# Ordering of the constant set-up writes on the GpSimd queue ahead of the main loop

A Trainium2 kernel in raw Bass, reviewed for correctness before it was run.

## The reference

~~~python
import numpy as np
import jax
import jax.numpy as jnp
def _softmax(x, axis=-1):
    return jax.nn.softmax(x, axis=axis)
def _gelu(x):
    return jax.nn.gelu(x, approximate=True)
def _silu(x):
    return jax.nn.silu(x)
def _sigmoid(x):
    return jax.nn.sigmoid(x)
def _layernorm(x, axis=-1, eps=1e-05):
    m = jnp.mean(x, axis=axis, keepdims=True)
    v = jnp.var(x, axis=axis, keepdims=True)
    return (x - m) / jnp.sqrt(v + eps)
def _scatter_add(tgt, idx, src, axis=0):
    return tgt.at[idx].add(src)
def _segment_sum(src, seg, n):
    return jax.ops.segment_sum(src, seg, n)
kernel_name = 'mk_xattn_ffn_d2_seqx_r4_319758'
def setup_inputs(seed: int=0):
    np.random.seed(seed)
    _w = jnp.asarray
    def _rec_inputs():
        import jax
        import jax.numpy as jnp
        _rk = jax.random.key(seed)
        x = -0.0002928 + 1 * jax.random.normal(jax.random.fold_in(_rk, 1), (32, 256, 256), jnp.float32)
        _lenS = 256 - jax.random.randint(jax.random.fold_in(_rk, 7), (32,), 0, max(1, 256 // 4) + 1, jnp.int32)
        _lenS2 = 256 - jax.random.randint(jax.random.fold_in(_rk, 8), (32,), 0, max(1, 256 // 4) + 1, jnp.int32)
        _ctx_1024P = jax.random.normal(jax.random.fold_in(_rk, 11), (32, 16, 256), jnp.float32)
        _ctx_1024c = jax.random.dirichlet(jax.random.fold_in(_rk, 511), 0.3 * jnp.ones((16,), jnp.float32), (32, 256))
        _ctx_1024t = jnp.einsum('bsk,bkd->bsd', _ctx_1024c, _ctx_1024P)
        _ctx_1024t = _ctx_1024t * jax.lax.rsqrt(jnp.mean(jnp.square(_ctx_1024t)) + 1e-12) * 0.953939
        ctx_1024 = -1.39393e-06 + 0.999914 * (_ctx_1024t + 0.3 * jax.random.normal(jax.random.fold_in(_rk, 611), (32, 256, 256), jnp.float32))
        return (x, ctx_1024)
    x, ctx_1024 = _rec_inputs()
    def _L0_xattn_setup():
        import jax, jax.numpy as jnp
        import numpy as np
        D_MODEL = 256
        NUM_HEADS = 16
        HEAD_DIM = D_MODEL // NUM_HEADS
        key = jax.random.key(seed)
        ks = jax.random.split(key, 11)
        B, T, S = (2, 512, 512)
        s = 1.0 / np.sqrt(D_MODEL)
        return {'query': jax.random.normal(ks[0], (B, T, D_MODEL), jnp.float32), 'key': jax.random.normal(ks[1], (B, S, D_MODEL), jnp.float32), 'value': jax.random.normal(ks[2], (B, S, D_MODEL), jnp.float32), 'Wq': jax.random.normal(ks[3], (D_MODEL, D_MODEL), jnp.float32) * s, 'bq': jnp.zeros((D_MODEL,), jnp.float32), 'Wk': jax.random.normal(ks[4], (D_MODEL, D_MODEL), jnp.float32) * s, 'bk': jnp.zeros((D_MODEL,), jnp.float32), 'Wv': jax.random.normal(ks[5], (D_MODEL, D_MODEL), jnp.float32) * s, 'bv': jnp.zeros((D_MODEL,), jnp.float32), 'Wo': jax.random.normal(ks[6], (D_MODEL, D_MODEL), jnp.float32) * s, 'bo': jnp.zeros((D_MODEL,), jnp.float32)}
    _L0_xattn_all = _L0_xattn_setup()
    _L0_xattn_in = {k: v for k, v in _L0_xattn_all.items() if k in ('Wq', 'bq', 'Wk', 'bk', 'Wv', 'bv', 'Wo', 'bo')}
    del _L0_xattn_all
    def _L0_ffn_setup():
        import jax, jax.numpy as jnp
        import numpy as np
        TAU = 1.0
        K_ROUTE = 3
        EPS = 1e-08
        def _route_combine_weights(x_addr, U, k, tau):
            z = x_addr @ U.T
            topv, topi = jax.lax.top_k(z, k)
            w = jax.nn.softmax(topv / (tau + EPS), axis=1)
            N, L = z.shape
            rows = jnp.arange(N)[:, None]
            return jnp.zeros((N, L), z.dtype).at[rows, topi].add(w)
        def _mixture(inp, C, W):
            L = W.shape[0]
            y = jnp.zeros((inp.shape[0], W.shape[1]), inp.dtype)
            for e in range(L):
                y = y + C[:, e:e + 1] * (inp @ W[e].T)
            return y
        key = jax.random.key(seed)
        ks = jax.random.split(key, 8)
        B, T, D_in, H, D_out, L, d_addr = (8, 2048, 256, 256, 256, 12, 64)
        def unit_rows(k, L_, d_):
            U = jax.random.normal(k, (L_, d_), dtype=jnp.float32)
            U = U - U.mean(axis=1, keepdims=True)
            return U / (jnp.linalg.norm(U, axis=1, keepdims=True) + EPS)
        def norm_tape(k, shape):
            W = jax.random.normal(k, shape, dtype=jnp.float32)
            n = jnp.sqrt(jnp.sum(W * W, axis=tuple(range(1, W.ndim)), keepdims=True)) + 1e-12
            return W / n
        x = jax.random.normal(ks[0], (B, T, D_in), dtype=jnp.float32)
        P_w = jax.random.normal(ks[1], (d_addr, D_in), dtype=jnp.float32) / np.sqrt(D_in)
        U1 = unit_rows(ks[2], L, d_addr)
        U2 = unit_rows(ks[3], L, d_addr)
        U3 = unit_rows(ks[4], L, d_addr)
        W1 = norm_tape(ks[5], (L, H, D_in))
        W2 = norm_tape(ks[6], (L, D_out, H))
        b2 = norm_tape(ks[7], (L, D_out))
        return {'x': x, 'P_w': P_w, 'U1': U1, 'U2': U2, 'U3': U3, 'W1': W1, 'W2': W2, 'b2': b2}
    _L0_ffn_all = _L0_ffn_setup()
    _L0_ffn_in = {k: v for k, v in _L0_ffn_all.items() if k in ('P_w', 'U1', 'U2', 'U3', 'W1', 'W2', 'b2')}
    del _L0_ffn_all
    def _L1_xattn_setup():
        import jax, jax.numpy as jnp
        import numpy as np
        NUM_HEADS = 16
        key = jax.random.key(seed)
        kq, kk, kv = jax.random.split(key, 3)
        B, S, DIM = (2, 512, 256)
        q = jax.random.normal(kq, (B, S, DIM), dtype=jnp.float32)
        k = jax.random.normal(kk, (B, S, DIM), dtype=jnp.float32)
        v = jax.random.normal(kv, (B, S, DIM), dtype=jnp.float32)
        return {'q': q, 'k': k, 'v': v}
    _L1_xattn_all = _L1_xattn_setup()
    _L1_xattn_in = {k: v for k, v in _L1_xattn_all.items() if k in ()}
    del _L1_xattn_all
    def _L1_ffn_setup():
        import jax, jax.numpy as jnp
        import numpy as np
        B, S, D = (1, 512, 256)
        E, K, F = (64, 8, 192)
        SF = 192
        C = 128
        ROUTED_SCALE = 1.0
        def _moe_forward(x, router_w, w_gate, w_up, w_down, ws_gate_up, ws_down):
            T = x.shape[0]
            logits = x.astype(jnp.float32) @ router_w.T
            probs = jax.nn.softmax(logits, axis=-1)
            topk_w, topk_ids = jax.lax.top_k(probs, K)
            topk_w = topk_w / jnp.sum(topk_w, axis=-1, keepdims=True)
            topk_w = topk_w.astype(x.dtype)
            N = T * K
            flat_e = topk_ids.reshape(-1)
            flat_w = topk_w.reshape(-1)
            tok = jnp.arange(N) // K
            onehot = flat_e[:, None] == jnp.arange(E)[None, :]
            pos = jnp.cumsum(onehot, axis=0)[jnp.arange(N), flat_e] - 1
            valid = pos < C
            idx = jnp.where(valid, flat_e * C + pos, E * C)
            x_buf = jnp.zeros((E * C + 1, x.shape[1]), x.dtype).at[idx].set(x[tok])
            xb = x_buf[:E * C].reshape(E, C, -1)
            g = jnp.einsum('ecd,edf->ecf', xb, w_gate)
            u = jnp.einsum('ecd,edf->ecf', xb, w_up)
            h = jax.nn.silu(g) * u
            y = jnp.einsum('ecf,efd->ecd', h, w_down).reshape(E * C, -1)
            safe = jnp.where(valid, idx, 0)
            contrib = y[safe] * (flat_w * valid.astype(flat_w.dtype))[:, None]
            routed = jax.ops.segment_sum(contrib, tok, num_segments=T)
            routed = routed * ROUTED_SCALE
            gu = x @ ws_gate_up
            sg, su = (gu[:, :SF], gu[:, SF:])
            shared = jax.nn.silu(sg) * su @ ws_down
            return routed + shared
        key = jax.random.key(seed)
        ks = jax.random.split(key, 7)
        w = 0.02
        return {'hidden_states': jax.random.normal(ks[0], (B, S, D), jnp.float32), 'router_w': jax.random.normal(ks[1], (E, D), jnp.float32) * w, 'w_gate': jax.random.normal(ks[2], (E, D, F), jnp.float32) * w, 'w_up': jax.random.normal(ks[3], (E, D, F), jnp.float32) * w, 'w_down': jax.random.normal(ks[4], (E, F, D), jnp.float32) * w, 'ws_gate_up': jax.random.normal(ks[5], (D, 2 * SF), jnp.float32) * w, 'ws_down': jax.random.normal(ks[6], (SF, D), jnp.float32) * w}
    _L1_ffn_all = _L1_ffn_setup()
    _L1_ffn_in = {k: v for k, v in _L1_ffn_all.items() if k in ('router_w', 'w_gate', 'w_up', 'w_down', 'ws_gate_up', 'ws_down')}
    del _L1_ffn_all
    return {'x': x, 'ctx_1024': ctx_1024, 'L0_xattn_Wq': _L0_xattn_in['Wq'], 'L0_xattn_bq': _L0_xattn_in['bq'], 'L0_xattn_Wk': _L0_xattn_in['Wk'], 'L0_xattn_bk': _L0_xattn_in['bk'], 'L0_xattn_Wv': _L0_xattn_in['Wv'], 'L0_xattn_bv': _L0_xattn_in['bv'], 'L0_xattn_Wo': _L0_xattn_in['Wo'], 'L0_xattn_bo': _L0_xattn_in['bo'], 'L0_ffn_P_w': _L0_ffn_in['P_w'], 'L0_ffn_U1': _L0_ffn_in['U1'], 'L0_ffn_U2': _L0_ffn_in['U2'], 'L0_ffn_U3': _L0_ffn_in['U3'], 'L0_ffn_W1': _L0_ffn_in['W1'], 'L0_ffn_W2': _L0_ffn_in['W2'], 'L0_ffn_b2': _L0_ffn_in['b2'], 'L1_ffn_router_w': _L1_ffn_in['router_w'], 'L1_ffn_w_gate': _L1_ffn_in['w_gate'], 'L1_ffn_w_up': _L1_ffn_in['w_up'], 'L1_ffn_w_down': _L1_ffn_in['w_down'], 'L1_ffn_ws_gate_up': _L1_ffn_in['ws_gate_up'], 'L1_ffn_ws_down': _L1_ffn_in['ws_down']}
def reference(x, ctx_1024, L0_xattn_Wq, L0_xattn_bq, L0_xattn_Wk, L0_xattn_bk, L0_xattn_Wv, L0_xattn_bv, L0_xattn_Wo, L0_xattn_bo, L0_ffn_P_w, L0_ffn_U1, L0_ffn_U2, L0_ffn_U3, L0_ffn_W1, L0_ffn_W2, L0_ffn_b2, L1_ffn_router_w, L1_ffn_w_gate, L1_ffn_w_up, L1_ffn_w_down, L1_ffn_ws_gate_up, L1_ffn_ws_down):
    import jax
    import jax.numpy as jnp
    def _L0_xattn_ref(query, key, value, Wq, bq, Wk, bk, Wv, bv, Wo, bo):
        import jax, jax.numpy as jnp
        import numpy as np
        D_MODEL = 256
        NUM_HEADS = 16
        HEAD_DIM = D_MODEL // NUM_HEADS
        B, T, _ = query.shape
        S = key.shape[1]
        q = query @ Wq.T + bq
        k = key @ Wk.T + bk
        v = value @ Wv.T + bv
        q = q.reshape(B, T, NUM_HEADS, HEAD_DIM).transpose(0, 2, 1, 3)
        k = k.reshape(B, S, NUM_HEADS, HEAD_DIM).transpose(0, 2, 1, 3)
        v = v.reshape(B, S, NUM_HEADS, HEAD_DIM).transpose(0, 2, 1, 3)
        scale = 1.0 / jnp.sqrt(jnp.asarray(HEAD_DIM, q.dtype))
        scores = jnp.einsum('bhtd,bhsd->bhts', q, k) * scale
        attn = jax.nn.softmax(scores, axis=-1)
        ctx = jnp.einsum('bhts,bhsd->bhtd', attn, v)
        ctx = ctx.transpose(0, 2, 1, 3).reshape(B, T, D_MODEL)
        return ctx @ Wo.T + bo
    def _L0_ffn_ref(x, P_w, U1, U2, U3, W1, W2, b2):
        import jax, jax.numpy as jnp
        import numpy as np
        TAU = 1.0
        K_ROUTE = 3
        EPS = 1e-08
        def _route_combine_weights(x_addr, U, k, tau):
            z = x_addr @ U.T
            topv, topi = jax.lax.top_k(z, k)
            w = jax.nn.softmax(topv / (tau + EPS), axis=1)
            N, L = z.shape
            rows = jnp.arange(N)[:, None]
            return jnp.zeros((N, L), z.dtype).at[rows, topi].add(w)
        def _mixture(inp, C, W):
            L = W.shape[0]
            y = jnp.zeros((inp.shape[0], W.shape[1]), inp.dtype)
            for e in range(L):
                y = y + C[:, e:e + 1] * (inp @ W[e].T)
            return y
        B, T, D = x.shape
        xf = x.reshape(B * T, D)
        xa = xf @ P_w.T
        C1 = _route_combine_weights(xa, U1, K_ROUTE, TAU)
        C2 = _route_combine_weights(xa, U2, K_ROUTE, TAU)
        C3 = _route_combine_weights(xa, U3, K_ROUTE, TAU)
        h = jax.nn.gelu(_mixture(xf, C1, W1), approximate=False)
        y = _mixture(h, C2, W2) + C3 @ b2
        return y.reshape(B, T, -1)
    def _L1_xattn_ref(q, k, v):
        import jax, jax.numpy as jnp
        import numpy as np
        NUM_HEADS = 16
        B, S, dim = q.shape
        H = NUM_HEADS
        D = dim // H
        scale = D ** (-0.5)
        qh = q.reshape(B, S, H, D) * scale
        kh = k.reshape(B, S, H, D)
        vh = v.reshape(B, S, H, D)
        scores = jnp.einsum('bqhd,bkhd->bhqk', qh, kh)
        weights = jax.nn.softmax(scores, axis=-1)
        out = jnp.einsum('bhqk,bkhd->bqhd', weights, vh)
        return out.reshape(B, S, dim)
    def _L1_ffn_ref(hidden_states, router_w, w_gate, w_up, w_down, ws_gate_up, ws_down):
        import jax, jax.numpy as jnp
        import numpy as np
        B, S, D = (1, 512, 256)
        E, K, F = (64, 8, 192)
        SF = 192
        C = 128
        ROUTED_SCALE = 1.0
        def _moe_forward(x, router_w, w_gate, w_up, w_down, ws_gate_up, ws_down):
            T = x.shape[0]
            logits = x.astype(jnp.float32) @ router_w.T
            probs = jax.nn.softmax(logits, axis=-1)
            topk_w, topk_ids = jax.lax.top_k(probs, K)
            topk_w = topk_w / jnp.sum(topk_w, axis=-1, keepdims=True)
            topk_w = topk_w.astype(x.dtype)
            N = T * K
            flat_e = topk_ids.reshape(-1)
            flat_w = topk_w.reshape(-1)
            tok = jnp.arange(N) // K
            onehot = flat_e[:, None] == jnp.arange(E)[None, :]
            pos = jnp.cumsum(onehot, axis=0)[jnp.arange(N), flat_e] - 1
            valid = pos < C
            idx = jnp.where(valid, flat_e * C + pos, E * C)
            x_buf = jnp.zeros((E * C + 1, x.shape[1]), x.dtype).at[idx].set(x[tok])
            xb = x_buf[:E * C].reshape(E, C, -1)
            g = jnp.einsum('ecd,edf->ecf', xb, w_gate)
            u = jnp.einsum('ecd,edf->ecf', xb, w_up)
            h = jax.nn.silu(g) * u
            y = jnp.einsum('ecf,efd->ecd', h, w_down).reshape(E * C, -1)
            safe = jnp.where(valid, idx, 0)
            contrib = y[safe] * (flat_w * valid.astype(flat_w.dtype))[:, None]
            routed = jax.ops.segment_sum(contrib, tok, num_segments=T)
            routed = routed * ROUTED_SCALE
            gu = x @ ws_gate_up
            sg, su = (gu[:, :SF], gu[:, SF:])
            shared = jax.nn.silu(sg) * su @ ws_down
            return routed + shared
        b, s, d = hidden_states.shape
        x = hidden_states.reshape(-1, d)
        out = _moe_forward(x, router_w, w_gate, w_up, w_down, ws_gate_up, ws_down)
        return out.reshape(b, s, d)
    x = x + _L0_xattn_ref(_layernorm(x, axis=-1), ctx_1024, ctx_1024, L0_xattn_Wq, L0_xattn_bq, L0_xattn_Wk, L0_xattn_bk, L0_xattn_Wv, L0_xattn_bv, L0_xattn_Wo, L0_xattn_bo)
    x = x + _L0_ffn_ref(_layernorm(x, axis=-1), L0_ffn_P_w, L0_ffn_U1, L0_ffn_U2, L0_ffn_U3, L0_ffn_W1, L0_ffn_W2, L0_ffn_b2)
    x = x + _L1_xattn_ref(_layernorm(x, axis=-1), ctx_1024, ctx_1024)
    x = x + _L1_ffn_ref(_layernorm(x, axis=-1), L1_ffn_router_w, L1_ffn_w_gate, L1_ffn_w_up, L1_ffn_w_down, L1_ffn_ws_gate_up, L1_ffn_ws_down)
    return x
_drawn_inputs = setup_inputs
def setup_inputs(seed=0):
    import zlib
    import numpy as np
    out = dict(_drawn_inputs(seed))
    spreads = {'L0_xattn_bq': (0.0, 0.409),
     'L0_xattn_bk': (0.0, 0.8),
     'L0_xattn_bv': (0.0, 0.1),
     'L0_xattn_bo': (0.0, 0.1)}
    factors = {'L0_ffn_U1': 8.0,
     'L0_ffn_U2': 8.0,
     'L0_ffn_W1': 8.0,
     'L0_ffn_W2': 8.0,
     'L1_ffn_router_w': 8.0,
     'L1_ffn_w_gate': 8.0,
     'L1_ffn_w_up': 8.0,
     'L1_ffn_w_down': 8.0,
     'L1_ffn_ws_gate_up': 5.553,
     'L1_ffn_ws_down': 5.561}
    for name, (base, spread) in spreads.items():
        noise = np.random.default_rng([zlib.crc32(name.encode()), seed]).standard_normal(out[name].shape)
        drawn = base * np.exp(spread * noise) if base else spread * noise
        out[name] = jnp.asarray(drawn.astype(out[name].dtype))
    for name, factor in factors.items():
        out[name] = (out[name] * factor).astype(out[name].dtype)
    return out
~~~

## The kernel before

This version failed with a data race:

~~~text
RaceCondition: Serialization hazard (Pool instruction with Q7 core 0 writing SBUF partitions 32-47 then Pool instruction with Q7 core 2 writing SBUF partitions 32-47): the earlier instruction is Pool instruction #18 and engine Pool is only synchronized with Pool instructions through #16 when the current instruction issues; two Q7 cores both reading, or both writing, the same 16 SBUF partitions at the same time can corrupt data and hang the Pool engine (seen on trn2 hardware). Make the Pool engine wait for the earlier instruction's completion before it issues the current one.
Earlier instruction:
I-3683 :  PL Memset out=[dt.float32@low2_set+32:[[1, 1], [1, 1]]] mode=Const constant=0  update:S[pool_own]++1
Current instruction:
I-3686 :  PL Memset out=[dt.float32@ones_set:[[256, 128], [1, 256]]] mode=Const constant=1065353216  update:S[pool_own]++1
~~~

Parts that the change does not touch are left out, as marked.

~~~python
from contextlib import ExitStack
import numpy as np
import concourse.bass as bass
from concourse import mybir
F32 = mybir.dt.float32
F32R = mybir.dt.float32r
BF16 = mybir.dt.bfloat16
U32 = mybir.dt.uint32
ALU = mybir.AluOpType
ACT = mybir.ActivationFunctionType
AX_X = mybir.AxisListType.X
P = 128
EPS = 1e-5
SENTINEL = -1.0e30
TAKEN = -3.0e30
EMPTIED = 8
class Queue:
    def __init__(self, engine):
        self.e, self.met = engine, {}
    def wait_ge(self, sem, value):
        if value > self.met.get(sem.name, 0):
            self.met[sem.name] = value
# ... lines 23 to 142 left out
def build(nc, x_in, ctx_in, ctxT_in, wqT_in, wkvT_in, woT_in, bq_in, bkv_in, bo_in, pw_in, uT_in,
          w1T_in, w2T_in, b2_in, rT_in, wg_in, wu_in, wd_in, wsgu_in, wsd_in, out_pad):
    NB, S, D = x_in.shape
    T = NB * S
    TILES = S // P
    DT = D // P
    H, HD = 16, D // 16
    PAIRS = H // 2
    HP = PAIRS // 2
    ROWS = P // 2
    L = w1T_in.shape[1]
    KR = 3
    NE = rT_in.shape[2]
    CAP = 128
    FH = wg_in.shape[2]
    FC = FH // 2
    ROW = D + NE + 1
    SLOTS = NE * CAP
    NXB = 5
    NU = 4
    K1, K2 = 3 * HD, 3 * HD + 2
    HB, HQ = 32, 4
    TERMS = ((0, 0), (1, 0), (0, 1))
    order = list(pieces(NB, L, NE))
    slots_dram = nc.dram_tensor("expert_slots", (SLOTS, ROW), F32, kind="Internal").ap()
    ctx = ExitStack()
    with ctx:
        def sb(name, shape, dt=F32):
            return ctx.enter_context(nc.sbuf_tensor(name, list(shape), dt))
        def ps(name):
            return ctx.enter_context(nc.psum_tensor(name, [P, 512], F32))
        def sem(name):
            return ctx.enter_context(nc.semaphore(name))
# ... lines 176 to 202 left out
        X = [x_mem[:, i] for i in range(NXB)]
# ... lines 204 to 257 left out
        NW, NX, NY = 3, 4, 3
        WGU = 2 * DT * FH
# ... lines 260 to 273 left out
        q_dram = nc.dram_tensor("q_parts", (2 * NB, 2, D, S), F32, kind="Internal").ap()
        k_dram = nc.dram_tensor("k_parts", (2, NB, 2, D, S), F32, kind="Internal").ap()
# ... lines 276 to 283 left out
        c_scat = sem("dispatch")
        c_gu, c_down = sems("gate_up_in", NW), sems("down_in", NW)
        c_er = sems("expert_rows", NX)
        p_const = sem("pool_const")
        p_c, p_pow, p_v, p_xc, p_mask = (sem(f"pool_{n}") for n in ("ctx_lo", "pow", "v", "xc", "mask"))
        a_id, a_g, a_w, a_b = sem("act_ident"), sem("act_g"), sem("act_w"), sem("act_b")
        a_c, a_qt, a_k, a_q, a_ot, a_rt, a_ht, a_dt, a_ex = (
            sem(f"act_{n}") for n in ("ctx_hi", "qt_hi", "k_hi", "q_hi", "ot_hi", "rt_hi", "ht_hi", "dt", "ex"))
        a_mT, a_e, a_out = (sem(f"act_{n}") for n in ("mT", "exp", "out"))
        a_z, a_gelu, a_c3, a_p, a_th, a_silu = (
            sem(f"act_{n}") for n in ("zexp", "gelu", "c3", "pexp", "tanh", "silu"))
        t_g, t_kp, t_vp, t_qt, t_q, t_ot, t_o, t_rt, t_z, t_mix, t_c3, t_b2, t_ht = (
            sem(f"pe_{n}") for n in ("g", "k", "v", "qt", "q", "ot", "o", "rt", "z", "mix", "c3", "b2", "ht"))
        t_dt, t_lg, t_pos, t_gate, t_up, t_dn, t_et, t_eg, t_ed = (
            sem(f"pe_{n}") for n in ("dt", "logits", "pos", "gate", "up", "down", "e_turn", "e_gate", "e_down"))
        t_s1, t_mx, t_s2, t_av, t_out = (sem(f"pe_{n}") for n in ("s1", "mx", "s2", "av", "out"))
        v_zero, v_g, v_w, v_b = sem("dve_zero"), sem("dve_g"), sem("dve_w"), sem("dve_b")
        v_seq = sem("dve_seq")
        v_ve, v_norm = sem("dve_veps"), sem("dve_norm")
        v_k, v_v, v_qt, v_q, v_ot, v_xo, v_rt, v_z, v_zd, v_C, v_mix, v_b2, v_ht = (
            sem(f"dve_{n}") for n in ("k", "v", "qt", "q", "ot", "xo", "rt", "z", "zd", "C", "mix", "b2", "ht"))
        v_ld, v_mask, v_row, v_cnt, v_idx, v_h1, v_h2, v_xd, v_id, v_eh, v_ey = (
            sem(f"dve_{n}") for n in ("ldiff", "mask", "row", "cnt", "idx", "h1", "h2", "xd", "id", "eh", "ey"))
        v_max, v_nm, v_co = (sem(f"dve_{n}") for n in ("max", "nm", "co"))
        kv_srcs = [(wq, wqT_in, DT * D), (wkv, wkvT_in, DT * 2 * D), (wo, woT_in, DT * D)]
        chunks = [([w[:, :, :].rearrange("p a b -> p (a b)") for w in ws], src.rearrange("p a b -> p (a b)"), n)
                  for ws, src, n in kv_srcs]
        for n, src in ((0, w1T_in), (1, w2T_in)):
            for l in range(0, L, 2):
                chunks.append(([w[:, l:l + 2, :, :].rearrange("p l a b -> p (l a b)") for w in wmix[n]],
                               src[:, l:l + 2, :, :].rearrange("p l a b -> p (l a b)"), 2 * DT * D))
        FIRST = len(kv_srcs)
        CHUNKS = len(chunks)
        HALVES = 4 * NB
        ln_of = {(p[2], p[3]): p[1] for p in order if p[0] == "ln1"}
        def out_rows(b):
            return out_pad[b * S:(b + 1) * S, :].rearrange("(t p) d -> p t d", p=P)
        def x_count(b):
            return 16 * (b // 2 + 1)
        def twice(v):
            return v.rearrange("(a d) -> a d", a=1).broadcast_to([2, D])
        def bias(rows, i):
            return rows[32 * i:32 * i + 2, :]
        def row_block(buf, k, r0, rows):
            return buf[ROWS * k + r0:ROWS * k + r0 + rows, :, :].bitcast(F32)
        def heads_of(src, h, k):
            return src[h * P:(h + 1) * P, :].rearrange("(n k r) s -> k r n s", k=2, r=HD)[k]
        def sync_program(sp):
            for i, src in enumerate((bq_in, bkv_in[0:D], bkv_in[D:2 * D], bo_in)):
                sp.e.dma_start(bias(b_raw, i), twice(src)).then_inc(c_w, 16)
            for dst, src in ((b2[:, :], b2_in), (pw[:, :], pw_in), (uT[:, :], uT_in), (rT[:, :, :], rT_in),
                             (wsgu[:, :, :], wsgu_in), (wsd[:, :, :], wsd_in)):
                sp.e.dma_start(dst, src).then_inc(c_w, 16)
            def load_chunk(c):
                if c >= 2:
                    sp.wait_ge(v_w, c - 1)
                sp.e.dma_start(stage[c % 2][:, 0:chunks[c][2]], chunks[c][1]).then_inc(c_stage[c % 2], 16)
            for c in range(FIRST):
                load_chunk(c)
            emptied = 0
            slots = slots_dram.rearrange("(e c) f -> c e f", c=CAP)
            for what, *a in order:
                if what == "load_x":
                    b, = a
                    if b >= NXB - 2:
                        sp.wait_ge(v_w, CHUNKS)
                    if b >= NXB:
                        sp.wait_ge(c_out[(b - NXB) % 2], 16 * ((b - NXB) // 2 + 1))
                    sp.e.dma_start(X[b % NXB][:, :, :], x_in[b].rearrange("(t p) d -> p t d", p=P)).then_inc(
                        c_x[b % 2], 16)
                elif what == "load_ctx":
                    b, = a
                    sp.wait_ge(p_c, b)
                    sp.wait_ge(p_v, min(NB, max(0, b - 3)))
                    sp.e.dma_start(ctxT[:, :, :], ctxT_in[b].rearrange("(a p) s -> p a s", p=P)).then_inc(c_ctxT, 16)
                elif what == "load_v":
                    b, = a
                    sp.wait_ge(p_c, min(NB, b + 4))
                    sp.wait_ge(p_v, b)
                    sp.e.dma_start(ctx_tok[:, :, :], ctx_in[b].rearrange("(t p) d -> p t d", p=P)).then_inc(c_ctx, 16)
                elif what == "ctx_split":
                    b, = a
                    sp.wait_ge(a_c, b + 1)
                    sp.wait_ge(p_c, b + 1)
                    for i in range(2):
                        sp.e.dma_start(k_dram[1, b, i].rearrange("(c p) s -> p c s", p=P),
                                       ctx_parts[i][:, :, :].bitcast(F32)).then_inc(c_kc, 16)
                elif what == "store_K":
                    b, = a
                    sp.wait_ge(v_k, b + 1)
                    for i in range(2):
                        sp.e.dma_start(k_dram[0, b, i].rearrange("(c p) s -> p c s", p=P),
                                       k_nat[i][:, :, :].bitcast(F32)).then_inc(c_k, 16)
                elif what in ("store_A", "store_C"):
                    b, = a
                    J = job_J[what[-1], b]
                    sp.wait_ge(v_q, J + 1)
                    for i in range(2):
                        sp.e.dma_start(q_dram[J, i].rearrange("(c p) s -> p c s", p=P),
                                       q_nat[i][:, :, :].bitcast(F32)).then_inc(c_q, 16)
                elif what == "spread":
                    layer, b, J, h, u = a
                    sp.wait_ge(c_q, 32 * (J + 1))
                    if layer == "A":
                        sp.wait_ge(c_k, 32 * (b + 1))
                    else:
                        sp.wait_ge(c_kc, 32 * (b + 1))
                    if u >= 3:
                        sp.wait_ge(t_s2, 4 * (u - 2))
                    sp.wait_ge(p_const, 2)
                    ks = k_dram[0 if layer == "A" else 1, b]
                    for i, r0 in ((0, 0), (1, HD), (0, 2 * HD)):
                        for k in range(2):
                            sp.e.dma_start(row_block(q_st[u % 3], k, r0, HD), heads_of(q_dram[J, i], h, k)).then_inc(
                                c_spread[u % 3], 16)
                    for i, r0 in ((0, 0), (0, HD), (1, 2 * HD)):
                        for k in range(2):
                            sp.e.dma_start(row_block(k_st[u % 3], k, r0, HD), heads_of(ks[i], h, k)).then_inc(
                                c_spread[u % 3], 16)
                elif what == "max_rows":
                    kind, b, J, h, u = a
                    sp.wait_ge(a_mT, u + 1)
                    for part in range(2):
                        for k in range(2):
                            r0 = (part * 2 + k) * HP
                            sp.e.dma_start(row_block(q_st[u % 3], k, K1 + part, 1),
                                           mT[u % 2][r0:r0 + HP, :].bitcast(F32)).then_inc(c_m[u % 2], 16)
                elif what == "d_down":
                    b, = a
                    sp.wait_ge(v_xd, b + 1)
                    sp.e.dma_start(out_rows(b), X[b % NXB][:, :, :]).then_inc(c_out[b % 2], 16)
                elif what == "w_mix":
                    load_chunk(FIRST + a[0])
                    if emptied < NE:
                        sp.wait_ge(p_const, 1)
                        sp.e.dma_start(slots[:, emptied:emptied + EMPTIED, :],
                                       empty_rows.unsqueeze(1).broadcast_to([P, EMPTIED, ROW])).then_inc(c_init, 16)
                        emptied += EMPTIED
                        if emptied >= NE:
                            sp.e.dma_start(out_pad[T:T + CAP, :], empty_rows[:, 0:D]).then_inc(c_init, 16)
                elif what == "e_turn":
                    e, = a
                    if e == 0:
                        sp.wait_ge(t_av, 2 * HALVES)
                        sp.wait_ge(v_w, CHUNKS)
                        sp.wait_ge(c_scat, 256 * NB)
                        sp.wait_ge(c_out[0], 16 * (NB // 2))
                        sp.wait_ge(c_out[1], 16 * (NB // 2))
                        for n in range(NX):
                            sp.e.dma_start(erow[n], slots_dram[n * CAP:(n + 1) * CAP, :]).then_inc(c_er[n], 16)
                        for n in range(NW):
                            for u, w in enumerate((wg_in, wu_in)):
                                sp.e.dma_start(ewgu[n][:, u], w[n].rearrange("(a p) f -> p a f", p=P)).then_inc(
                                    c_gu[n], 16)
                            sp.e.dma_start(down_mem[n], wd_in[n].rearrange("(a p) d -> p a d", p=FC)).then_inc(
                                c_down[n], 16)
                elif what == "e_gate":
                    e = a[0] + NW
                    if e < NE:
                        sp.wait_ge(t_eg, e - NW + 1)
                        for u, w in enumerate((wg_in, wu_in)):
                            sp.e.dma_start(ewgu[e % NW][:, u], w[e].rearrange("(a p) f -> p a f", p=P)).then_inc(
                                c_gu[e % NW], 16)
                elif what == "e_down":
                    e = a[0] + NW
                    if e < NE:
                        sp.wait_ge(t_ed, e - NW + 1)
                        sp.e.dma_start(down_mem[e % NW], wd_in[e].rearrange("(a p) d -> p a d", p=FC)).then_inc(
                            c_down[e % NW], 16)
                    e = a[0] + NX
                    if e < NE:
                        sp.wait_ge(v_ey, e - NX + 1)
                        sp.wait_ge(v_id, e - NX + 1)
                        sp.e.dma_start(erow[e % NX], slots_dram[e * CAP:(e + 1) * CAP, :]).then_inc(c_er[e % NX], 16)
            sp.wait_ge(c_add, 16 * NE)
            sp.wait_ge(c_init, 16 * (NE // EMPTIED + 1))
        def gpsimd_program(pool):
            own = Steps(sem("pool_own"))
            ident0 = hid[:, 0, 0:P]
            pool.e.memset(ident0, 0.0).then_inc(*own.up())
            pool.wait_ge(own.sem, own.n)
            pool.e.affine_select(out=ident0, in_=ident0, compare_op=ALU.not_equal, fill=1.0, base=0,
                                 pattern=[[-1, P]], channel_multiplier=1).then_inc(p_id, 1)
            pool.e.memset(before[:, :], 1.0).then_inc(*own.up())
            pool.wait_ge(own.sem, own.n)
            pool.e.affine_select(out=before[:, :], in_=before[:, :], compare_op=ALU.is_ge, fill=0.0, base=-1,
                                 pattern=[[1, P]], channel_multiplier=-1).then_inc(*own.up())
            pool.e.memset(ones_bf[:, :], 1.0).then_inc(*own.up())
            pool.e.memset(minus_half[:, :], -0.5).then_inc(*own.up())
            pool.e.iota(token_no[:, :], [[0, 1]], base=0, channel_multiplier=1,
                        allow_small_or_imprecise_dtypes=True).then_inc(*own.up())
            pool.e.memset(empty_rows, 0.0).then_inc(*own.up())
            pool.e.iota(expert_end[:, :], [[-CAP, NE]], base=SLOTS, channel_multiplier=0,
                        allow_small_or_imprecise_dtypes=True).then_inc(*own.up())
            pool.wait_ge(own.sem, own.n)
            pool.e.tensor_scalar(empty_rows[:, ROW - 1:ROW], token_no[:, :], float(T), None, ALU.add).then_inc(p_const, 1)
            pool.e.memset(low2[:, :], -1.0).then_inc(*own.up())
            pool.wait_ge(own.sem, own.n)
            for i in range(4):
                pool.e.memset(low2[32 * i:32 * i + 1, :], 0.0).then_inc(*own.up())
            pool.e.memset(ones[:, :].bitcast(F32), 1.0).then_inc(*own.up())
            for t in k_st:
                pool.e.memset(t[:, :, :].bitcast(F32), 1.0).then_inc(*own.up())
            for t in q_st:
                pool.e.memset(t[:, :, :].bitcast(F32), 0.0).then_inc(*own.up())
            pool.wait_ge(own.sem, own.n)
            pool.e.memset(minus_half[:, :], -0.5).then_inc(p_const, 1)
            for what, *a in order:
                if what == "ctx_split":
                    b, = a
                    pool.wait_ge(a_c, b + 1)
                    pool.wait_ge(t_vp, b)
                    pool.wait_ge(c_kc, 32 * b)
                    pool.e.tensor_tensor(ctx_parts[1][:, :, :], ctxT[:, :, :], ctx_parts[0][:, :, :].bitcast(F32),
                                         ALU.subtract).then_inc(p_c, 1)
                elif what == "ln1":
                    ln = a[0]
                    pool.wait_ge(v_ve, ln + 1)
                    pool.e.tensor_tensor(rstd[ln % 2][:, :], veps[ln % 2][:, :], minus_half[:, :],
                                         ALU.pow).then_inc(p_pow, 1)
                elif what == "v_copy":
                    b, = a
                    pool.wait_ge(c_ctx, 16 * (b + 1))
                    if b:
                        pool.wait_ge(t_av, 4 * job_J["C", b - 1] + 4)
                    pool.wait_ge(v_zero, 1)
                    pool.e.tensor_copy(v_x[1][:, :, :, 0:HD],
                                       ctx_tok[:, :, :].rearrange("p t (h r) -> p t h r", h=H)).then_inc(p_v, 1)
                elif what == "c_done":
                    b, = a
                    pool.wait_ge(v_co, 2 * job_J["C", b] + 2)
                    pool.wait_ge(v_norm, 2 * ln_of["C", b] + 2)
                    pool.e.tensor_tensor(X[b % NXB][:, :, :], X[b % NXB][:, :, :], ctx_o[:, :, :],
                                         ALU.add).then_inc(p_xc, 1)
                elif what == "d_top":
                    b, = a
                    pool.wait_ge(v_mask, b + 1)
                    pool.wait_ge(t_pos, b)
                    pool.e.tensor_copy(pmask_bf[:, :, :], pmask[:, :, :]).then_inc(p_mask, 1)
                elif what == "d_pos":
                    b, = a
                    pool.wait_ge(v_idx, b + 1)
                    pool.wait_ge(v_row, b + 1)
                    pool.wait_ge(v_norm, 2 * ln_of["D", b] + 2)
                    pool.wait_ge(c_init, 16 * (NE // EMPTIED + 1))
                    for t in range(TILES):
                        for k in range(8):
                            pool.e.indirect_dma_start(
                                out=slots_dram, out_offset=bass.IndirectOffsetOnAxis(ap=sidx[b % 2][:, t, k:k + 1], axis=0),
                                in_=row[:, t, :], in_offset=None, bounds_check=SLOTS - 1,
                                oob_is_err=False).then_inc(c_scat, 16)
                elif what == "e_down":
                    e, = a
                    pool.wait_ge(v_ey, e + 1)
                    pool.wait_ge(v_id, e + 1)
                    pool.wait_ge(c_out[0], 16 * (NB // 2))
                    pool.wait_ge(c_out[1], 16 * (NB // 2))
                    pool.wait_ge(c_add, 16 * e)
                    pool.e.indirect_dma_start(
                        out=out_pad, out_offset=bass.IndirectOffsetOnAxis(ap=eid[e % NX], axis=0), in_=ey[e % NY],
                        in_offset=None, bounds_check=T + CAP - 1, oob_is_err=True, compute_op=ALU.add).then_inc(c_add, 16)
            pool.wait_ge(c_add, 16 * NE)
        def scalar_program(act):
            act.wait_ge(p_id, 1)
            act.e.copy(identr[:, :], hid[:, 0, 0:P]).then_inc(a_id, 1)
            act.wait_ge(c_w, 16 * 10)
            for i in range(4):
                act.e.copy(bias(b_rows, i), bias(b_raw, i)).then_inc(a_b, 1)
            def split_hi(c):
                act.wait_ge(c_stage[c % 2], 16 * (c // 2 + 1))
                act.e.copy(chunks[c][0][0], stage[c % 2][:, 0:chunks[c][2]]).then_inc(a_w, 1)
            act.wait_ge(t_g, 1)
            act.e.copy(gT[0][:, :, :], misc[:, 0:DT * 64].rearrange("p (t n) -> p t n", t=DT)[:, :, 0:3 * L]).then_inc(a_g, 1)
            for c in range(FIRST):
                split_hi(c)
            def hi(parts, sem_):
                act.e.copy(parts[0][:, :, :], misc[:, :].rearrange("p (a b) -> p a b", a=DT)).then_inc(sem_, 1)
            for what, *a in order:
                if what == "w_mix":
                    split_hi(FIRST + a[0])
                elif what == "ctx_split":
                    b, = a
                    act.wait_ge(c_ctxT, 16 * (b + 1))
                    act.wait_ge(t_vp, b)
                    act.wait_ge(c_kc, 32 * b)
                    act.e.copy(ctx_parts[0][:, :, :], ctxT[:, :, :]).then_inc(a_c, 1)
                elif what == "q_turn":
                    b, = a
                    act.wait_ge(t_qt, b + 1)
                    act.wait_ge(t_o, b)
                    hi(a_parts, a_qt)
                elif what == "k_proj":
                    b, = a
                    act.wait_ge(t_kp, b + 1)
                    act.wait_ge(c_q, 32 * job_J["A", b])
                    hi(k_nat, a_k)
                elif what in ("q_proj", "c_turn"):
                    b, = a
                    J = job_J["A" if what == "q_proj" else "C", b]
                    act.wait_ge(t_q, J + 1)
                    if what == "q_proj":
                        act.wait_ge(c_k, 32 * (b + 1))
                    else:
                        act.wait_ge(c_q, 32 * J)
                    hi(q_nat, a_q)
                elif what == "o_turn":
                    b, = a
                    act.wait_ge(t_ot, b + 1)
                    act.wait_ge(t_q, job_J["A", min(b + 1, NB - 1)] + 1)
                    hi(a_parts, a_ot)
                elif what == "r_turn":
                    b, = a
                    act.wait_ge(t_rt, b + 1)
                    act.wait_ge(t_mix, 2 * L * b)
                    hi(r_parts, a_rt)
                elif what == "h_turn":
                    b, = a
                    act.wait_ge(t_ht, b + 1)
                    act.wait_ge(t_mix, 2 * L * b + L)
                    hi(h_parts, a_ht)
                elif what == "max_rows":
                    kind, b, J, h, u = a
                    act.wait_ge(t_mx, u + 1)
                    act.wait_ge(c_m[u % 2], 64 * (u // 2))
                    act.e.copy(mT[u % 2], misc[0:4 * HP, 0:S]).then_inc(a_mT, 1)
                elif what == "s2":
                    kind, b, J, h, u, j = a
                    act.wait_ge(t_s2, 4 * u + j + 1)
                    act.wait_ge(t_av, max(0, 2 * (u - 1) + j // 2 + 1))
                    for k in range(2):
                        act.e.activation(exps[:, j % NU, k, :, :].rearrange("p t s -> p (t s)"), bank2[k][:, :], ACT.Exp,
                                         scale=0.25).then_inc(a_e, 1)
                elif what == "av" and a[5] == 1:
                    u = a[4]
                    act.wait_ge(t_av, 2 * u + 2)
                    act.wait_ge(t_out, u)
                    act.e.copy(out_sb[:, :, :].rearrange("p g s -> p (g s)"), attn_out[:, :]).then_inc(a_out, 1)
                elif what == "r_top":
                    b, = a
                    act.wait_ge(v_zd, b + 1)
                    act.e.activation(zexp[:, :, :, :], zexp[:, :, :, :], ACT.Exp).then_inc(a_z, 1)
                elif what == "gelu":
                    b, = a
                    act.wait_ge(v_mix, 2 * L * b + L)
                    act.e.activation(hid[:, :, :], hid[:, :, :], ACT.Gelu).then_inc(a_gelu, 1)
                elif what == "c3":
                    b, = a
                    act.wait_ge(t_c3, b + 1)
                    act.wait_ge(t_b2, b)
                    act.wait_ge(t_g, 1)
                    act.e.copy(c3T[:, :], misc[0:L, 0:S]).then_inc(a_c3, 1)
                elif what == "d_turn":
                    b, = a
                    act.wait_ge(t_dt, b + 1)
                    act.wait_ge(t_up, b)
                    act.wait_ge(v_w, CHUNKS)
                    act.e.copy(xdT[:, :, :], misc[:, :].rearrange("p (a b) -> p a b", a=DT)).then_inc(a_dt, 1)
                elif what == "d_logits":
                    b, = a
                    act.wait_ge(v_ld, b + 1)
                    act.e.activation(prob[:, :, :], prob[:, :, :], ACT.Exp).then_inc(a_p, 1)
                elif what == "d_gate":
                    b, = a
                    act.wait_ge(t_gate, b + 1)
                    act.wait_ge(t_dn, b)
                    act.wait_ge(v_w, CHUNKS)
                    act.e.activation(sT_a[:, :, :], misc[0:FC, :].rearrange("p (f s) -> p f s", f=2), ACT.Tanh,
                                     scale=0.5).then_inc(a_th, 1)
                elif what == "e_turn":
                    e, = a
                    act.wait_ge(t_et, e + 1)
                    if e >= 4:
                        act.wait_ge(t_eg, e - 3)
                    else:
                        act.wait_ge(t_q, HALVES // 2)
                        act.wait_ge(t_rt, NB)
                    act.e.copy(exT[e % 4], (misc, bank1[0])[e % 2][:, 0:D].rearrange("p (a t) -> p a t", a=DT)).then_inc(a_ex, 1)
                elif what == "e_gate":
                    e, = a
                    act.wait_ge(t_eg, e + 1)
                    act.wait_ge(t_ed, e - 1)
                    act.wait_ge(t_dn, NB)
                    v = mixp[e % 2][0:FC, :].rearrange("p (u f s) -> p u f s", u=2, f=2)
                    act.e.activation(ehid[e % 2], v[:, 0], ACT.Silu).then_inc(a_silu, 1)
        def vector_program(dve):
            seq = Steps(v_seq)
            for t in v_x:
                dve.e.memset(t[:, :, :, HD:HD + 1], 1.0).then_inc(*seq.up())
            dve.e.memset(zb[:, :, :, L:], SENTINEL).then_inc(*seq.up())
            dve.e.memset(top3[:, :, :, KR:], SENTINEL).then_inc(*seq.up())
            dve.e.memset(attn_out[:, :], 0.0).then_inc(*seq.up())
            dve.wait_ge(v_seq, seq.n)
            dve.e.memset(seen_cnt[0][:, :], 0.0).then_inc(v_zero, 1)
            dve.wait_ge(t_g, 1)
            dve.wait_ge(a_g, 1)
            dve.e.tensor_tensor(gT[1][:, :, :], misc[:, 0:DT * 64].rearrange("p (t n) -> p t n", t=DT)[:, :, 0:3 * L],
                                gT[0][:, :, :].bitcast(F32), ALU.subtract).then_inc(v_g, 1)
            dve.wait_ge(a_b, 4)
            dve.wait_ge(p_const, 2)
            for i in range(4):
                dve.e.scalar_tensor_tensor(bias(b_rows, i), bias(b_rows, i).bitcast(F32), bias(low2, i), bias(b_raw, i),
# ... lines 685 to 1248 left out
def kernel(**inputs):
# ... lines 1250 to 1281 left out
    args = [nc.dram_tensor("in_" + n, v.shape, mybir.dt.from_np(v.dtype), kind="ExternalInput").ap()
            for n, v in arrays.items()]
    nb, s, d = a["x"].shape
    out = nc.dram_tensor("out", (nb * s + P, d), F32, kind="ExternalOutput").ap()
# ... lines 1286 to 1289 left out
~~~

## The change

The GpSimd queue builds constants for the whole kernel, among them the identity, the strict upper mask, `low2`, `ones`, and the initial contents of `k_st` and `q_st`. `low2` holds 0 in rows 0, 32, 64 and 96 and -1 elsewhere. One vector instruction per bias can then leave the rounded high part in one row and the remainder in the next. The change makes GpSimd wait for each one-row write of `low2` before it issues its next instruction, so that writes starting at partitions 32, 64 and 96 are finished before full-height writes begin.

~~~diff
--- before.py
+++ after.py
@@ -480,8 +480,9 @@
             pool.e.memset(low2[:, :], -1.0).then_inc(*own.up())
             pool.wait_ge(own.sem, own.n)
             for i in range(4):
                 pool.e.memset(low2[32 * i:32 * i + 1, :], 0.0).then_inc(*own.up())
+                pool.wait_ge(own.sem, own.n)
             pool.e.memset(ones[:, :].bitcast(F32), 1.0).then_inc(*own.up())
             for t in k_st:
                 pool.e.memset(t[:, :, :].bitcast(F32), 1.0).then_inc(*own.up())
             for t in q_st:
~~~

## The check

The check is the build for the chip, then a run in the instruction-level simulator with its race detector on. The run must end, and the outputs must be finite and agree with the reference within bounds. The ways it can end:

A. it passes
B. a data race: two accesses to the same memory (SBUF, PSUM or DRAM) that nothing orders, a PSUM bank conflict among them
C. a semaphore race: a wait that different increments can meet, or an increment or clear that is not ordered with a wait and can change what the wait sees
D. deadlock or hang: instructions wait on each other for ever, whether the build finds the cycle, the simulator stops, or the run times out
E. NaN or inf turns up in an output or on the way
F. wrong values: finite, but they differ from the reference by more than the check allows
G. a read of memory that was never written or still holds another tile's data, or an access out of bounds
H. the build refuses the kernel: no space, an operand or instruction that the hardware rules do not allow, or a check of the builder such as low-precision accumulation
I. the chip stops the program with an error

## The review, before the run

**Reported hazard.** `low2[32 * i:32 * i + 1, :]` has one active channel. The tool message shows core 0 writing partitions 32-47 for i=1. The full-height `ones` memset gives partitions 32-47 to core 2. The same clash holds for i=2 (64-79) and i=3 (96-111) against `ones`. It would also hold against the `k_st` and `q_st` memsets if the one-row writes were still in flight. The Trainium skill's "GPSIMD Engine Reference" says consecutive Pool instructions are not a barrier between the Q7 cores, so a semaphore wait is the right tool.

**Does the wait cover all four rows?** Each memset increments through `own.up()`, and the new `pool.wait_ge(own.sem, own.n)` follows inside the loop. Four increments meet four waits, each for the current total. The last wait comes after i=3 and before `ones`. `own.n` grows every trip, so the cached value in `Queue.met` cannot suppress a wait.

**The other direction.** The full-height `low2` memset is waited on before the loop. The `tensor_scalar` on `empty_rows` signals `p_const`, not `own`, but it precedes that memset. The detector tracks a prefix ("synchronized with Pool instructions through #16"). It also did not flag the row-32 write against that instruction in the previous run. Closed.

**Remaining GpSimd instructions.** The program is shown in full. `ones`, `k_st`, `q_st`, `minus_half`, `ctx_parts`, `rstd`, `v_x[1]`, `X` and `pmask_bf` are all accessed with `:` in the partition dimension. With 128-row tensors, core k keeps partitions 16k to 16k+15. No other partition-offset compute access is visible.

**Deadlock.** `own.sem` is raised only by GpSimd instructions already issued ahead of each wait, so the new waits need no other engine. Consumers of `p_const` still see exactly two increments.

**Readers of `low2` and `ones`.** DVE runs `dve.wait_ge(p_const, 2)` before `scalar_tensor_tensor`. The second `p_const` increment follows a wait on all `own` increments. The second `minus_half` memset rewrites the same value. Its `pow` reader waits for `v_ve`, which DVE should raise only after it has passed `p_const` 2.

**Bias values.** Row 32i gives `b_rows * 0 + b_raw`, rounded by the output dtype. Row 32i+1 gives `b_raw - hi`. Both rows of `low2`, `b_raw` and `b_rows` are written. `c_w` gets 10 DMAs, or 160, matching `16 * 10`. `a_b` gets 4, matching the DVE wait.

**Other counts checked.**
- `c_init`: 64/8 = 8 fills plus one padding write, or 144, matching `16 * (NE // EMPTIED + 1)`. There are 12 `w_mix` chunks to carry them.
- `c_scat`: 16 indirect DMAs per batch, or 256 per batch, matching `256 * NB`.
- `q_st[u % 3]`: `t_s2 >= 4 * (u - 2)` means unit u-3 has finished.
- `exps`: the `t_av` wait covers the same slot of unit u-1.
- `exT[e % 4]` and `ehid[e % 2]`: `t_eg >= e - 3` and `t_ed >= e - 1` cover the previous users.
- `erow` is reloaded only after `v_ey` and `v_id`. The accumulating DMAs are serialised by `c_add`.

**Least trust.** The earlier run stopped in the prologue, so that run gives no evidence for the main loop. Two places there cannot be fully closed from the visible text. First, `c_x[b % 2]` and `c_out[b % 2]` serve five X buffers, so two same-parity transfers in flight could blur a wait unless `order` separates them. Second, GpSimd indirect DMAs read `sidx` from all partitions with ordinary GpSimd work around them. The `c_out` case is safe if `load_x(b)` precedes `d_down(b-3)`, which a five-buffer pipeline makes natural. Routing numerics depend on top-k staying stable, and the three-term float32r split is aimed at that.

The edit closes the reported fault completely and adds no dependency on another engine. The remaining risk is code the detector had not reached.

A 0.63, B 0.15, C 0.04, D 0.04, E 0.02, F 0.07, G 0.02, H 0.02, I 0.01

Forecast: A

## The result

The version deadlocked.

~~~text
DeadlockException: Deadlock detected!
simulate(): machine quiescent with 17 timeline(s) still parked — deadlock:
  core 0 I-10362: parked on SemWait { wait: SyncWait { sync_type: semaphore, id: 141, ant_name: Some("act_qt_hi"), wait_mode: sem_ge_imm, wait_value: Some(2), wait_reg: None }, receive_overhead_ns: 7 }
  core 0 I-10364: parked on DeviceAcquire { device: Engine { engine: DVE, component: WAIT_STAGE }, role: OTHER, parts: DeviceParts { mask: 65535, mode: 0 } }
  core 0 I-10366: parked on DeviceAcquire { device: Engine { engine: DVE, component: WAIT_STAGE }, role: OTHER, parts: DeviceParts { mask: 65535, mode: 0 } }
  core 0 I-10368: parked on DeviceAcquire { device: Engine { engine: DVE, component: WAIT_STAGE }, role: OTHER, parts: DeviceParts { mask: 65535, mode: 0 } }
  core 0 I-10370: parked on DeviceAcquire { device: Engine { engine: DVE, component: WAIT_STAGE }, role: OTHER, parts: DeviceParts { mask: 65535, mode: 0 } }
  core 0 I-10372: parked on DeviceAcquire { device: Engine { engine: DVE, component: WAIT_STAGE }, role: OTHER, parts: DeviceParts { mask: 65535, mode: 0 } }
  core 0 I-10374: parked on DeviceAcquire { device: Engine { engine: DVE, component: WAIT_STAGE }, role: OTHER, parts: DeviceParts { mask: 65535, mode: 0 } }
  core 0 I-10376: parked on DeviceAcquire { device: Engine { engine: DVE, component: WAIT_STAGE }, role: OTHER, parts: DeviceParts { mask: 65535, mode: 0 } }
  core 0 I-149: parked on SemWait { wait: SyncWait { sync_type: semaphore, id: 195, ant_name: Some("dve_q"), wait_mode: sem_ge_imm, wait_value: Some(2), wait_reg: None }, receive_overhead_ns: 0 }
  core 0 I-22496: parked on SemWait { wait: SyncWait { sync_type: semaphore, id: 194, ant_name: Some("dve_qt"), wait_mode: sem_ge_imm, wait_value: Some(2), wait_reg: None }, receive_overhead_ns: 12 }
  core 0 I-3710: parked on SemWait { wait: SyncWait { sync_type: semaphore, id: 190, ant_name: Some("dve_veps"), wait_mode: sem_ge_imm, wait_value: Some(3), wait_reg: None }, receive_overhead_ns: 35 }
  core 0 I-3713: parked on DeviceAcquire { device: Engine { engine: Pool, component: WAIT_STAGE }, role: OTHER, parts: DeviceParts { mask: 65535, mode: 0 } }
  core 0 I-6426: parked on SemWait { wait: SyncWait { sync_type: semaphore, id: 164, ant_name: Some("pe_o"), wait_mode: sem_ge_imm, wait_value: Some(1), wait_reg: None }, receive_overhead_ns: 8 }
  core 0 I-6428: parked on DeviceAcquire { device: Engine { engine: Activation, component: WAIT_STAGE }, role: OTHER, parts: DeviceParts { mask: 65535, mode: 0 } }
[cut]
~~~

## The repair

A later version passed the same check. Against the failing version:

~~~diff
--- before.py
+++ after.py
@@ -565,19 +565,19 @@
                 elif what == "ctx_split":
                     b, = a
                     act.wait_ge(c_ctxT, 16 * (b + 1))
                     act.wait_ge(t_vp, b)
                     act.wait_ge(c_kc, 32 * b)
                     act.e.copy(ctx_parts[0][:, :, :], ctxT[:, :, :]).then_inc(a_c, 1)
                 elif what == "q_turn":
                     b, = a
                     act.wait_ge(t_qt, b + 1)
-                    act.wait_ge(t_o, b)
+                    act.wait_ge(t_o, max(0, b - 1))
                     hi(a_parts, a_qt)
                 elif what == "k_proj":
                     b, = a
                     act.wait_ge(t_kp, b + 1)
                     act.wait_ge(c_q, 32 * job_J["A", b])
                     hi(k_nat, a_k)
                 elif what in ("q_proj", "c_turn"):
                     b, = a
                     J = job_J["A" if what == "q_proj" else "C", b]
~~~

## Why

**The fault.** It is one wait in `scalar_program`, under `q_turn`:

`act.wait_ge(t_o, b)`

The line is the same before and after the change. The earlier run ended at the race report in GpSimd's set-up, so that run did not show it.

**Two uses of one buffer.** `q_turn` ends in `hi(a_parts, a_qt)`. `o_turn` also writes `a_parts`, after `act.wait_ge(t_q, job_J["A", min(b + 1, NB - 1)] + 1)`. So `o_turn` of batch 0 may start only after the layer-A query projection of batch 1. That projection needs the output of `q_turn` of batch 1. Together with the repaired wait shown above, the sequence of writers is `q_turn` 0, `q_turn` 1, `o_turn` 0, `q_turn` 2, `o_turn` 1, and so on.

**The arithmetic.** At b = 0 the wait asks for 0 and does nothing. At b = 1 it asks for `pe_o` ≥ 1, the output projection of batch 0. That is the message `"pe_o"` with `wait_value: Some(1)` on I-6426. The only visible wait on `t_o` is this one.

**Positions in each queue, then the waits.**
- ScalarE: `q_turn` of batch 1 stands ahead of `o_turn` of batch 0. Had `o_turn` 0 already passed, its `t_q` wait would have been met, which needs `q_turn` 1. ScalarE holds at `pe_o` ≥ 1.
- TensorE: the wait for `dve_qt` ≥ 2 (I-22496) stands ahead of the batch-0 output projection, since `pe_o` is still below 1. The SP, GpSimd and ScalarE programs never wait on `v_qt`, and VectorE is parked elsewhere, so this waiter is TensorE by elimination.
- VectorE: I-10362 holds at `act_qt_hi` ≥ 2, ahead of the step that would raise `dve_qt` to 2.
- `act_qt_hi` reaches 2 only through the `hi(a_parts, a_qt)` that ScalarE is holding back.

ScalarE waits for TensorE, TensorE for VectorE, and VectorE for ScalarE. The loop cannot open at any speed.

**Bystanders.** I-149 waits for `dve_q` ≥ 2, which is `sp.wait_ge(v_q, J + 1)` with J = 1. I-3710 waits for `dve_veps` ≥ 3, which is `pool.wait_ge(v_ve, ln + 1)` with ln = 2. Both wait on the stopped VectorE. The `DeviceAcquire` entries shown name the wait stages of VectorE, GpSimd and ScalarE, the engines already held.

**The repair.** `act.wait_ge(t_o, max(0, b - 1))` asks `q_turn` 1 for nothing, and asks `q_turn` b (b ≥ 2) for the output projection of batch b − 2. In the sequence above that projection is the last reader of `a_parts` before `q_turn` b writes. The query projection of batch b − 1 was already waited for in `o_turn` b − 2. For b = 1 the earlier reader is the batch-0 query projection, covered by the `t_q` wait under `q_proj` if `order` puts that entry first. This cures the cycle and keeps the reuse guard; it does not merely silence the check. It is the only line in the repair, and the repaired version passed.

The added `pool.wait_ge(own.sem, own.n)` has nothing to do with the deadlock. It let the run go past the race report.

**Not settled.** The TensorE and VectorE programs and `pieces` are left out, so their order is read from the parked waits, and the readers of `a_parts` and what each semaphore counts are read from the names. The tool output is also cut.

## On a chip

It would hang on a chip as well: three in-order instruction streams wait on semaphores that only the next one in the ring can raise. This rests on the code, the parked waits and the Trainium skill's "Debugging Trainium Hangs", which names an unsatisfiable set of semaphore waits as a cause of kernel hangs; no chip run is shown.

## The review in hindsight

The step that went wrong is the deadlock paragraph: "`own.sem` is raised only by GpSimd instructions already issued ahead of each wait, so the new waits need no other engine." That is true, but it limits the search for cycles to the four new waits. The closing paragraph's "adds no dependency on another engine" repeats that limit, and D got 0.04.

The review itself noted that the earlier run "gives no evidence for the main loop". It checked slots such as `exps`, `exT` and `erow`, but never `a_parts`, which two different ScalarE branches write. Its least trust went to `c_x` and `c_out` and to the indirect DMAs that read `sidx`, none of which plays a part in the cycle.

The printed ScalarE code, with the semaphores taken by their names, was enough to find the fault. Take `q_turn` with b = 1: it needs `t_o` ≥ 1, the output projection of batch 0. That projection needs `o_turn` with b = 0, which needs `t_q` at `job_J["A", 1] + 1`, the query projection of batch 1. That needs `q_turn` with b = 1. Two branches and two trip numbers close the circle.

The review was right that the new waits cover the reported Q7 clash: the later version keeps them and passes.

## What to carry to other kernels

When a fix lets a run go past an early stop, check the waits behind that stop as if they were new, because the failed run is no evidence that they can be met. For a buffer shared by two stages of a software pipeline, write out the sequence of writers with batch numbers, and check that the waits ahead of each write cover every reader of the contents it replaces, and that none of those readers depends on the waiter. A wait that follows the batch index without the pipeline's offset can ask for work that itself depends on the waiter. Try the first trip at which the wait value is above zero.
